# A change to a kernel

A Trainium2 kernel in Tile for eight cores. Each change is traced through the code before it is run; then its result is given, and at the end why.

## The inputs

From the reference program:

~~~python
kernel_name = 'mk_macaron_d1_jaxref_r4_a3cb0b'
~~~

The reference program's inputs, by name, type and shape, before any split over the cores:

~~~text
L0_attn_x: bfloat16 [2, 2048, 256]
L0_attn_Wq: bfloat16 [256, 256]
L0_attn_bq: bfloat16 [256]
L0_attn_Wk: bfloat16 [256, 1024]
L0_attn_bk: bfloat16 [1024]
L0_attn_Wv: bfloat16 [256, 1024]
L0_attn_bv: bfloat16 [1024]
L0_attn_Wo: bfloat16 [1024, 256]
L0_attn_bo: bfloat16 [256]
L0_attn_Wc: bfloat16 [16, 64]
L0_ffn_W_r: bfloat16 [256, 256]
L0_ffn_W_k: bfloat16 [256, 256]
L0_ffn_W_v: bfloat16 [256, 256]
L0_ffn_mu_r: bfloat16 [256]
L0_ffn_mu_k: bfloat16 [256]
~~~

## The kernel

This version passes the check below.

~~~python
import numpy as np
from concourse import bass, mybir
bf16 = mybir.dt.bfloat16
f32 = mybir.dt.float32
AF = mybir.ActivationFunctionType
OP = mybir.AluOpType
ALL = ("core_a", "core_b", "hbm")
G8 = [list(range(8))]
EPS = 1e-5
def input_shard_spec():
    return {
        "L0_attn_x": ("core_a", None, None),
        "L0_attn_Wq": (None, ALL),
        "L0_attn_bq": (ALL,),
        "L0_attn_Wk": (None, ALL),
        "L0_attn_bk": (ALL,),
        "L0_attn_Wv": (None, ALL),
    }
def _select_table():
    t = np.zeros((8, 32, 8), np.float32)
    for c in range(8):
        b, r = divmod(c, 4)
        for i in range(4):
            k = 4 * i + r - 1
            if k >= 0:
                t[c, k, i] = 1.0
                t[c, 8 * (k // 4) + 4 * b + k % 4, 4 + i] = 1.0
    return t
def kernel(tc, ins, outs):
    nc = tc.nc
    x = ins["L0_attn_x"]
    W = {k: ins["L0_ffn_W_" + k] for k in "rkv"}
    table = nc.inline_tensor(_select_table(), name="halo_select")
    from contextlib import ExitStack
    with ExitStack() as es:
        cst = es.enter_context(tc.sbuf_pool(name="cst", bufs=1))
        sm = es.enter_context(tc.sbuf_pool(name="sm", bufs=8))
        wk = es.enter_context(tc.sbuf_pool(name="wk", bufs=4))
        pp = es.enter_context(tc.sbuf_pool(name="pp", bufs=5))
        ps_o = es.enter_context(tc.psum_pool(name="ps_o", bufs=2))
        es_x = es.enter_context(ExitStack())
        ps_x = es_x.enter_context(tc.psum_pool(name="ps_x", bufs=5))
        es.enter_context(tc.manual_schedule(engines={mybir.EngineType.PE}))
        def const(shape, dt, name):
            return cst.tile(shape, dt, name=name)
        wld = {k: const([128, 2, 256], bf16, "wld_" + k) for k in "rkv"}
        xb = const([128, 4, 256], bf16, "xb")
        xh = const([16, 256], bf16, "xh")
        sel32 = const([32, 8], f32, "sel32")
        mu4 = const([4, 128], bf16, "mu4")
        wq = const([128, 2, 32], bf16, "wq")
        wcp = const([128, 128], bf16, "wcp")
        bqp = const([128, 1], bf16, "bqp")
        bk = const([128, 1], bf16, "bk")
        wkk = const([128, 2, 128], bf16, "wkk")
        wv = const([128, 2, 128], bf16, "wv")
        wo = const([128, 8, 256], bf16, "wo")
        bvc = const([128, 8], bf16, "bvc")
        bo = const([1, 256], bf16, "bo")
        bo2 = const([1, 256], bf16, "bo2")
        one1 = const([1, 128], bf16, "one1")
        xa = [const([128, 8, 256], bf16, f"xa{i}") for i in range(4)]
        yr = [const([128, 8, 128], bf16, f"yr{i}") for i in range(4)]
        og = [const([128, 8, 256], bf16, f"og{i}") for i in range(4)]
        hal = const([32, 256], bf16, "hal")
        qT = [[const([128, 512], bf16, f"qT{b}{i}") for i in range(4)] for b in range(2)]
        kT = [[const([128, 512], bf16, f"kT{b}{i}") for i in range(4)] for b in range(2)]
        V = [[const([128, 4, 2, 65], bf16, f"v{b}{i}") for i in range(4)] for b in range(2)]
        ident = const([128, 128], bf16, "ident")
        mhalf = const([128, 4], f32, "mhalf")
        dummy = const([128, 1], f32, "dummy")
        wz = const([128, 512], bf16, "wz")
        nc.vector.memset(wz[:], 0.0)
        nc.vector.memset(ident[:], 1.0)
        nc.vector.memset(mhalf[:], -0.5)
        for b in range(2):
            for i in (1, 2, 3):
                nc.vector.memset(kT[b][i][:], 0.0)
        nc.scalar.dma_start(out=wld["k"][:], in_=W["k"].rearrange("(a p) c -> p a c", p=128))
        nc.scalar.dma_start(out=xh[:], in_=x[0].rearrange("(k p) f -> k p f", p=128)[:, 127, :])
        for z, k in enumerate("kr"):
            nc.scalar.dma_start(out=mu4[2 * z:2 * z + 2, :], in_=ins["L0_ffn_mu_" + k].rearrange("(a p) -> a p", p=128))
        pid = nc.sync.partition_id()
        rr = nc.sync.snap(pid % 4) if hasattr(nc.sync, "snap") else pid % 4
        xv = x[0].rearrange("(i q p) f -> q p i f", i=4, q=4, p=128)
        nc.sync.dma_start(out=xb[:, 0, :], in_=xv[bass.ds(rr, 1), :, 0, :].rearrange("o p f -> (o p) f"))
        nc.sync.dma_start(out=wld["r"][:], in_=W["r"].rearrange("(a p) c -> p a c", p=128))
        nc.sync.dma_start(out=sel32[:], in_=table[bass.ds(pid, 1), :, :].rearrange("o p f -> (o p) f"))
        nc.sync.dma_start(out=wld["v"][:], in_=W["v"].rearrange("(a p) c -> p a c", p=128))
        nc.sync.dma_start(out=xb[:, 1:4, :], in_=xv[bass.ds(rr, 1), :, 1:4, :].rearrange("o p i f -> (o p) i f"))
        warm_t = ps_x.tile([128, 512], f32, tag="warm", bufs=1, name="warm")
        def warm(n, cols=512, out=None):
            for _ in range(n):
                nc.tensor.matmul((warm_t[:] if out is None else out)[:, 0:cols], lhsT=wz[:, 0:128], rhs=wz[:, 0:cols], start=True, stop=True,
                                 skip_group_check=True)
        warm(4)
        nc.gpsimd.affine_select(out=ident[:], in_=ident[:], pattern=[[-1, 128]], compare_op=OP.is_equal,
                                fill=0.0, base=0, channel_multiplier=1)
        nc.gpsimd.memset(wcp[:], 0.0)
        nc.gpsimd.memset(bqp[:], 0.0)
        wcT = const([128, 144], bf16, "wcT")
        wko = const([128, 2, 144], bf16, "wko")
        nc.gpsimd.memset(wcT[:, 128:144], 0.0)
        nc.gpsimd.memset(wko[:, :, 128:144], 0.0)
        nc.gpsimd.memset(one1[:], 1.0)
        for b in range(2):
            for i in range(4):
                nc.gpsimd.memset(V[b][i][:, :, :, 64:65], 1.0)
        nc.scalar.activation(dummy[:], mhalf[:, 0:1], AF.Exp)
        nc.sync.dma_start(out=wkk[:], in_=ins["L0_attn_Wk"].rearrange("(a p) c -> p a c", p=128))
        nc.sync.dma_start(out=wcp[16:32, 0:64], in_=ins["L0_attn_Wc"][:, :])
        nc.sync.dma_start(out=wcp[80:96, 64:128], in_=ins["L0_attn_Wc"][:, :])
        nc.sync.dma_start(out=wq[:], in_=ins["L0_attn_Wq"].rearrange("(a p) c -> p a c", p=128))
        bq_ = ins["L0_attn_bq"].rearrange("(h p o) -> h p o", h=2, o=1)
        nc.sync.dma_start(out=bqp[0:16, :], in_=bq_[0])
        nc.sync.dma_start(out=bqp[64:80, :], in_=bq_[1])
        nc.sync.dma_start(out=bk[:], in_=ins["L0_attn_bk"].rearrange("(p o) -> p o", o=1))
        nc.sync.dma_start(out=wv[:], in_=ins["L0_attn_Wv"].rearrange("(a p) c -> p a c", p=128))
        nc.sync.dma_start(out=bvc[:], in_=ins["L0_attn_bv"].rearrange("(a p) -> p a", p=128))
        nc.sync.dma_start(out=wo[:], in_=ins["L0_attn_Wo"].rearrange("(a p) c -> p a c", p=128))
        nc.sync.dma_start(out=bo[:], in_=ins["L0_attn_bo"].rearrange("(o f) -> o f", o=1))
        cc = es.enter_context(tc.collective(
            replica_groups=G8, sems=18,
            shared_outs=[t[:] for t in xa + yr + og] + [hal[:]]))
        sems = list(cc.sems)
        def bcast(dst, src, **kw):
            s = sems.pop(0)
            inc = cc.remote_dma_broadcast_einops(dst, src, remote_sem=s, **kw)
            cc.wait_inc(s, inc, acquire=[dst])
        x_open = [True]
        clock = [0.0]
        there = {}
        def arrive(i):
            there[i] = clock[0] + 3.4
        early = [True]
        def psum(shape, dt, name):
            if x_open[0]:
                return ps_x.tile(shape, dt, tag="x", name=name)
            return ps_o.tile(shape, dt, tag="o", name=name)
        def copy_out(dst, src):
            if early[0]:
                nc.scalar.copy(dst, src)
            else:
                nc.vector.tensor_copy(dst, src)
        def ln_stats(src, n, between=None):
            st = sm.tile([n, 6], f32, name="st", tag="st")
            nc.vector.bn_stats(st[:], src)
            if between is not None:
                between()
            mv = sm.tile([n, 2], f32, name="mv", tag="mv")
            nc.vector.bn_aggr(mv[:], st[:])
            ve = sm.tile([n, 1], f32, name="ve", tag="ve")
            nc.vector.tensor_scalar(ve[:], mv[:, 1:2], EPS, None, op0=OP.add)
            rs = sm.tile([n, 1], f32, name="rs", tag="rs")
            nc.gpsimd.tensor_tensor(rs[:], ve[:], mhalf[:n, 0:1], op=OP.pow)
            return mv, rs
        def ln_apply(src, dst, st):
            nc.vector.tensor_scalar(dst, src, st[0][:, 0:1], st[1][:], op0=OP.subtract, op1=OP.mult)
        def transposed(src):
            pt = psum([128, 2, 128], bf16, "ptx")
            for ct in range(2):
                nc.tensor.transpose(pt[:, ct, :], src[:, ct * 128:(ct + 1) * 128], ident[:])
            return pt
        wT = {}
        def ffn(xt, resid, out, halo=None):
            pk = psum([128, 2, 128], f32, "pk")
            for s in range(2):
                if s == 1 and halo is not None:
                    halo()
                for jt in range(2):
                    for ct in range(2):
                        nc.tensor.matmul(pk[:, jt, :], lhsT=wT["k"][s][:, ct, jt * 128:(jt + 1) * 128],
                                         rhs=xt[:, ct, 1 - s:129 - s], start=(s == 0 and jt == 0 and ct == 0),
                                         stop=(s == 1 and ct == 1), skip_group_check=True)
            rk = wk.tile([128, 2, 128], bf16, name="rk", tag="rk")
            if early[0]:
                nc.scalar.activation(rk[:], pk[:], AF.Relu)
            else:
                nc.vector.tensor_scalar(rk[:], pk[:], 0.0, None, op0=OP.max)
            if not early[0]:
                yield 0.55, 0
            pr = psum([128, 256], f32, "pr")
            n = 0
            for s in range(2):
                for ct in range(2):
                    nc.tensor.matmul(pr[:], lhsT=xt[:, ct, 1 - s:129 - s], rhs=wT["r"][s][:, ct, :],
                                     start=(n == 0), stop=(n == 3))
                    n += 1
            if early[0]:
                yield 0.8
            k2 = wk.tile([128, 2, 128], bf16, name="k2", tag="k2")
            nc.vector.tensor_tensor(k2[:], rk[:], rk[:], op=OP.mult)
            th = wk.tile([128, 256], f32, name="th", tag="th")
            nc.scalar.activation(th[:], pr[:], AF.Tanh, scale=0.5)
            if not early[0]:
                yield 0.55, 1.0
            pv = psum([128, 256], f32, "pv")
            for jt in range(2):
                nc.tensor.matmul(pv[:], lhsT=k2[:, jt, :], rhs=wT["v"][:, jt, :], start=(jt == 0), stop=(jt == 1))
            if early[0]:
                yield 0.3
            u = wk.tile([128, 256], f32, name="u", tag="u")
            nc.vector.scalar_tensor_tensor(u[:], th[:], 1.0, pv[:], op0=OP.add, op1=OP.mult)
            nc.vector.tensor_tensor(out, u[:], resid, op=OP.add)
        xnh = const([16, 256], bf16, "xnh")
        xt1 = [const([128, 2, 129], bf16, f"xt1_{i}") for i in range(4)]
        x1 = [const([128, 256], f32, f"x1_{i}") for i in range(4)]
        def stage1(i, st=None):
            if st is None:
                st = ln_stats(xb[:, i, :], 128)
                yield 0, 2.0, 0.7
            xn = wk.tile([128, 256], bf16, name="xn", tag="xn")
            ln_apply(xb[:, i, :], xn[:], st)
            if not early[0]:
                yield 0, 0.6, 0.4
            pt = transposed(xn)
            if early[0]:
                yield 0.1
            (nc.vector.tensor_copy if i == 0 else copy_out)(xt1[i][:, :, 1:129], pt[:])
            yield 0.1, 0.8
            yield from ffn(xt1[i], xb[:, i, :], x1[i][:])
            st = ln_stats(x1[i][:], 128)
            if early[0]:
                yield 0
            else:
                yield 0.3, 2.3, 1.7
            xn2 = wk.tile([128, 256], bf16, name="xn2", tag="xn")
            ln_apply(x1[i][:], xn2[:], st)
            if not early[0]:
                yield 0, 0.6, 0.4
            pt = transposed(xn2)
            if early[0]:
                yield 0.1
            xs = wk.tile([128, 2, 128], bf16, name="xs", tag="xs")
            copy_out(xs[:], pt[:])
            bcast(xa[i][:], xs[:].rearrange("p a t -> p (a t)"), repeat="R p f -> S p R f")
            arrive(i)
        sel = const([32, 8], bf16, "sel")
        muf = const([128, 2, 2], f32, "muf")
        omu = const([128, 2, 2], f32, "omu")
        wT["v"] = const([128, 2, 256], bf16, "wvT")
        for k in "kr":
            wT[k] = (const([128, 2, 256], bf16, f"w{k}T1"), const([128, 2, 256], bf16, f"w{k}T2"))
        def weight_t(k):
            pt = ps_x.tile([128, 2, 256], bf16, tag="x", name="pt")
            for ct in range(2):
                for dt_ in range(2):
                    nc.tensor.transpose(pt[:, ct, dt_ * 128:(dt_ + 1) * 128],
                                        wld[k][:, dt_, ct * 128:(ct + 1) * 128], ident[:])
            return pt
        es_d = ExitStack()
        es_d.enter_context(tc.manual_schedule(engines={mybir.EngineType.PE, mybir.EngineType.DVE}))
        if True:
            ptk = weight_t("k")
            pm = ps_x.tile([128, 4], bf16, tag="x", name="pm")
            nc.tensor.transpose(pm[:], mu4[:], ident[0:4, 0:4])
            def mixing():
                nc.vector.tensor_copy(muf[:].rearrange("p a b -> p (a b)"), pm[:])
                nc.vector.tensor_scalar(omu[:], muf[:], -1.0, 1.0, op0=OP.mult, op1=OP.add)
            sth = ln_stats(xh[:], 16)
            st0 = ln_stats(xb[:, 0, :], 128, mixing)
            s1 = [stage1(i, None if i else st0) for i in range(4)]
            for s, m_ in ((0, muf), (1, omu)):
                for ct in range(2):
                    nc.scalar.activation(wT["k"][s][:, ct, :], ptk[:, ct, :], AF.Copy, scale=m_[:, 0, ct:ct + 1])
            warm(1)
            ptr = weight_t("r")
            for ct in range(2):
                nc.scalar.activation(wT["r"][1][:, ct, :], ptr[:, ct, :], AF.Copy, scale=omu[:, 1, ct:ct + 1])
            nc.vector.tensor_copy(sel[:], sel32[:])
            ln_apply(xh[:], xnh[:], sth)
            ph = ps_x.tile([128, 2, 4], f32, tag="x", name="ph")
            for ct in range(2):
                nc.tensor.matmul(ph[:, ct, :], lhsT=xnh[:, ct * 128:(ct + 1) * 128], rhs=sel[0:16, 0:4],
                                 start=True, stop=True)
            warm(1, 256)
            next(s1[0])
            for i in range(4):
                nc.vector.tensor_copy(xt1[i][:, :, 0:1], ph[:, :, i:i + 1])
            next(s1[0])
            ptv = weight_t("v")
            nc.scalar.mul(wT["v"][:], ptv[:], 0.25)
            nc.vector.tensor_tensor(wT["r"][0][:], ptr[:], muf[:, 1, :].unsqueeze(2).to_broadcast([128, 2, 256]), op=OP.mult)
        next(s1[1])
        next(s1[0])
        next(s1[0])
        wkT = const([128, 2, 128], bf16, "wkT")
        wcomb = const([128, 2, 128], bf16, "wcomb")
        bcomb = const([128, 1], f32, "bcomb")
        bkc = const([128, 1], f32, "bkc")
        def prep_q():
            pq = psum([128, 3, 128], bf16, "pq")
            for ct in range(2):
                nc.tensor.transpose(pq[:, ct, :], wkk[:, ct, :], ident[:])
            nc.tensor.transpose(pq[:, 2, :], wcp[:], ident[:])
            nc.scalar.copy(wkT[:], pq[:, 0:2, :])
            nc.scalar.copy(wcT[:, 0:128], pq[:, 2, :])
            yield
            pw = psum([128, 2, 128], f32, "pw")
            for ct in range(2):
                nc.tensor.matmul(pw[:, ct, :], lhsT=wkT[:, ct, :], rhs=wcT[:, 0:128], start=True, stop=True)
            nc.scalar.copy(wko[:, :, 0:128], pw[:])
            pb = psum([128, 2], f32, "pb")
            for s_ in range(2):
                nc.tensor.matmul(pb[:, s_:s_ + 1], lhsT=wcT[:, 16 * s_:16 * s_ + 128], rhs=bk[:], start=True, stop=True)
            nc.scalar.copy(wcomb[:], pw[:])
            nc.gpsimd.tensor_copy(wcomb[:].rearrange("p a (h d) -> p a h d", h=2)[:, :, :, 0:16],
                                  wq[:].rearrange("p a (h d) -> p a h d", h=2))
            nc.scalar.activation(bcomb[:], pb[:, 0:1], AF.Identity, bias=bqp[:])
            nc.scalar.copy(bkc[:], pb[:, 1:2])
        Y = [const([128, 8, 128], bf16, f"Y{i}") for i in range(4)]
        rec = const([128, 2, 8, 4], f32, "rec")
        def project(b, i):
            if not x_open[0]:
                while i not in there:
                    yield 0, 0.5
                if there[i] > clock[0]:
                    yield 0, there[i] - clock[0]
            xv_ = xa[i][:].rearrange("p r (a t) -> p a r t", a=2)
            halves = ((0, 2), (2, 4)) if (b, i) == (0, 0) else ((0, 4),)
            for z0, z1 in halves:
                zs = slice(128 * z0, 128 * z1)
                p_ = psum([128, 128 * (z1 - z0)], f32, "pqk")
                for ct in range(2):
                    nc.tensor.matmul(p_[:], lhsT=wcomb[:, ct, :], rhs=xv_[:, ct, 4 * b + z0:4 * b + z1, :],
                                     start=(ct == 0), stop=(ct == 1))
                nc.vector.tensor_scalar(qT[b][i][:, zs], p_[:], bcomb[:], None, op0=OP.add)
                if i == 0:
                    p_ = psum([128, 128 * (z1 - z0)], f32, "pk0")
                    for ct in range(2):
                        nc.tensor.matmul(p_[:], lhsT=wko[:, ct, 16:144], rhs=xv_[:, ct, 4 * b + z0:4 * b + z1, :],
                                         start=(ct == 0), stop=(ct == 1))
                    nc.scalar.activation(kT[b][i][:, zs], p_[:], AF.Identity, bias=bkc[:])
            if i == 0:
                yield 1.06, 0
            else:
                nc.sync.dma_start(out=kT[b][i][0:80, :], in_=qT[b][i][16:96, :])
                yield 0.55, 0, 0.7
            p_ = psum([128, 4, 128], f32, "pvv")
            for q in range(4):
                for ct in range(2):
                    nc.tensor.matmul(p_[:, q, :], lhsT=xv_[:, ct, 4 * b + q, :], rhs=wv[:, ct, :],
                                     start=(ct == 0), stop=(ct == 1))
            (nc.scalar.copy if i == 0 else nc.vector.tensor_copy)(
                V[b][i][:, :, :, 0:64], p_[:].rearrange("p q (h l) -> p q h l", h=2))
            yield 0.55, 0, 0.6
        def fold_bv():
            pb = psum([1, 256], f32, "pbo")
            for kt in range(8):
                nc.tensor.matmul(pb[:], lhsT=bvc[:, kt:kt + 1], rhs=wo[:, kt, :], start=(kt == 0), stop=(kt == 7))
            bof = const([1, 256], f32, "bof")
            nc.vector.tensor_tensor(bof[:], pb[:], bo[:], op=OP.add)
            nc.gpsimd.tensor_copy(bo[:], bof[:])
            nc.gpsimd.tensor_tensor(bo2[:], bof[:], bo[:], op=OP.subtract)
            yield 1.1, 0
        def out_proj(po, yT, kts=range(8)):
            for kt in kts:
                nc.tensor.matmul(po[:], lhsT=yT[:, kt, :], rhs=wo[:, kt, :], start=(kt == 0), stop=False)
            if kts[-1] == 7:
                nc.tensor.matmul(po[:], lhsT=one1[:], rhs=bo[:], start=False, stop=False)
                nc.tensor.matmul(po[:], lhsT=one1[:], rhs=bo2[:], start=False, stop=True)
        def finalize(i):
            tail = i == 3
            yT = wk.tile([128, 8, 128], bf16, name="yT", tag="yT")
            if tail:
                pts = [psum([128, 4, 128], bf16, "pty") for _ in range(2)]
                for z in range(2):
                    for kt in range(4):
                        nc.tensor.transpose(pts[z][:, kt, :], yr[i][:, 4 * z + kt, :], ident[:])
                nc.scalar.copy(yT[:, 0:4, :], pts[0][:])
                nc.vector.tensor_copy(yT[:, 4:8, :], pts[1][:])
                warm(3, 256, tail_t)
            else:
                for z in range(2):
                    if z:
                        yield 0.35, 0.3
                    pt = psum([128, 4, 128], bf16, "pty")
                    for kt in range(4):
                        nc.tensor.transpose(pt[:, kt, :], yr[i][:, 4 * z + kt, :], ident[:])
                    nc.vector.tensor_copy(yT[:, 4 * z:4 * z + 4, :], pt[:])
            yield 0.35, 0.9
            po = psum([128, 256], f32, "po")
            if tail:
                out_proj(po, yT)
            else:
                for z in range(3):
                    if z:
                        yield 0.45, 0, 0, True
                    out_proj(po, yT, [(0, 1, 2), (3, 4, 5), (6, 7)][z])
            x2 = wk.tile([128, 256], f32, name="x2", tag="x2")
            nc.vector.tensor_tensor(x2[:], po[:], x1[i][:], op=OP.add)
            st = ln_stats(x2[:], 128)
            if tail:
                warm(10, 256, tail_t)
            else:
                yield 0.45, 2.0, 1.0
            xn3 = wk.tile([128, 256], bf16, name="xn3", tag="xn3")
            ln_apply(x2[:], xn3[:], st)
            bcast(hal[8 * i:8 * i + 8, :], xn3[127:128, :], repeat="R p f -> S (R p) f")
            sent = clock[0]
            yield 0, 1.0, 0.4
            pt = transposed(xn3)
            xt = wk.tile([128, 2, 129], bf16, name="xt3", tag="xt3")
            copy_out(xt[:, :, 1:129], pt[:])
            if tail:
                warm(2, 256, tail_t)
            yield 0.2, 1.5
            def halo():
                ph = psum([128, 2, 1], f32, "ph3")
                n = 8 * (i + 1)
                for ct in range(2):
                    nc.tensor.matmul(ph[:, ct, :], lhsT=hal[0:n, ct * 128:(ct + 1) * 128],
                                     rhs=sel[0:n, 4 + i:5 + i], start=True, stop=True)
                nc.vector.tensor_copy(xt[:, :, 0:1], ph[:])
                if tail:
                    warm(2, 256, tail_t)
            ob = wk.tile([128, 256], bf16, name="ob", tag="ob")
            if not tail:
                while clock[0] < sent + 3.4:
                    yield 0, sent + 3.4 - clock[0], 0
                halo()
                yield 0.05, 0.6
            yield from ffn(xt, x2[:], ob[:], halo=halo if tail else None)
            for z in range(2 if tail else 1):
                ps = slice(64 * z, 64 * z + 64) if tail else slice(0, 128)
                bcast(og[i][ps, :, :], ob[ps, :], repeat="R p f -> S p R f")
                for b in range(2):
                    (nc.scalar if tail and b else nc.sync).dma_start(
                        out=outs[0][b, 512 * i:512 * i + 512, :].rearrange("(r p) f -> p r f", p=128)[ps],
                        in_=og[i][ps, 4 * b:4 * b + 4, :])
        steps = [(b, g, p) for i in range(4) for b in range(2) for g in (2 * i, 2 * i + 1)
                 for p in [g] + list(range(g))]
        S_t, P_t, acc_t = {}, {}, {}
        def qk(t):
            b, g, p = steps[t]
            S = S_t[t] = ps_s.tile([128, 2, 512], f32, tag="S", name="S")
            for kt in range(2):
                d = 128 if (p == g and kt == 1) else 0
                ki, kq = divmod(2 * p + kt, 4)
                for h in range(2):
                    hs = slice(64 * h, 64 * h + 64)
                    nc.tensor.matmul(S[:, h, 256 * kt:256 * kt + 256 - d],
                                     lhsT=kT[b][ki][hs, kq * 128:(kq + 1) * 128],
                                     rhs=qT[b][g // 2][hs, 256 * (g % 2) + d:256 * (g % 2) + 256],
                                     start=True, stop=True)
        def softexp(t):
            b, g, p = steps[t]
            S = S_t.pop(t)
            P = P_t[t] = pp.tile([128, 2, 512], bf16, tag="P", name="P")
            n = 384 if p == g else 512
            nc.scalar.activation(P[:, :, 0:n], S[:, :, 0:n], AF.Exp, scale=0.125)
            if p == g:
                Pd = P[:].rearrange("p h (k c) -> p h k c", k=2)[:, :, :, 0:128]
                nc.gpsimd.affine_select(out=Pd, in_=Pd, pattern=[[0, 2], [0, 2], [1, 128]], compare_op=OP.is_ge,
                                        fill=0.0, base=0, channel_multiplier=-1)
        units = [(b, g) for i in range(4) for b in range(2) for g in (2 * i, 2 * i + 1)]
        whole = set(units[:4] + units[-1:])
        def av(t):
            b, g, p = steps[t]
            P = P_t.pop(t)
            first, last = p == g, p == (g - 1 if g else 0)
            full = (b, g) in whole
            if first:
                z0 = units.index((b, g)) % 2
                acc_t[(b, g)] = [ps_a.tile([128, 2, 2, 65], f32, tag=f"acc{z}", name=f"acc{z}")
                                 for z in ([z0] if full else [0, 1])]
            acc = acc_t[(b, g)]
            for kt in range(2):
                ki, kq = divmod(2 * p + kt, 4)
                for h in range(2):
                    for qb in range(2):
                        if first and kt == 1 and qb == 0:
                            continue
                        col = 256 * kt + 128 * qb - (128 if first and kt == 1 else 0)
                        for z in range(len(acc)):
                            zs = slice(0, 128) if full else slice(64 * z, 64 * z + 64)
                            nc.tensor.matmul(acc[z][:, h, qb, :], lhsT=P[zs, h, col:col + 128],
                                             rhs=V[b][ki][zs, kq, h, :],
                                             start=(first and kt == 0 and h == 0 and qb == 0),
                                             stop=(last and kt == 1), skip_group_check=True)
            if last:
                if full:
                    u = acc[0]
                else:
                    lo = wk.tile([128, 2, 2, 65], f32, name="lo", tag="lo")
                    nc.vector.tensor_copy(lo[:], acc[0][:])
                    u = wk.tile([128, 2, 2, 65], f32, name="su", tag="su")
                    nc.vector.tensor_tensor(u[:], lo[:], acc[1][:], op=OP.add)
                rc = rec[:, b, g, :].rearrange("p (h q) -> p h q", h=2)
                nc.vector.reciprocal(rc, u[:, :, :, 64])
                i = g // 2
                s0 = 4 * b + 2 * (g % 2)
                nc.vector.tensor_tensor(
                    Y[i][:, s0:s0 + 2, :].rearrange("p q (h l) -> p h q l", h=2), u[:, :, :, 0:64],
                    rc.unsqueeze(3).to_broadcast([128, 2, 2, 64]), op=OP.mult)
        def hop(task):
            for c in task:
                return c
            return None
        def drain(task):
            for _ in task:
                pass
        pq_ = prep_q()
        hop(pq_)
        hop(s1[1])
        hop(s1[1])
        hop(s1[0])
        drain(pq_)
        hop(s1[1])
        hop(s1[2])
        hop(s1[1])
        hop(s1[0])
        hop(s1[0])
        hop(s1[2])
        hop(s1[1])
        hop(s1[2])
        hop(s1[2])
        hop(s1[2])
        warm(1, 256)
        proj = {(b, i): project(b, i) for i in range(4) for b in range(2)}
        hop(s1[1])
        hop(s1[1])
        hop(proj[(0, 0)])
        es_x.close()
        x_open[0] = False
        ps_s = es.enter_context(tc.psum_pool(name="ps_s", bufs=2, reuse_waits="tile"))
        ps_a = es.enter_context(tc.psum_pool(name="ps_a", bufs=1, reuse_waits="tile"))
        qk(0)
        softexp(0)
        class Task:
            def __init__(self, gen, due, ready=0.0):
                self.gen, self.due, self.ready = gen, due, ready
        first_step = {}
        for t, (b, g, p) in enumerate(steps):
            first_step.setdefault((b, g // 2), t)
        tasks = [Task(proj[(b, i)], first_step[(b, i)] - 5) for i in range(1, 4) for b in range(2)]
        tasks += [Task(s1[2], -100), Task(s1[3], first_step[(0, 3)] - 10), Task(fold_bv(), 40)]
        tasks.sort(key=lambda k: k.due)
        act_end = [0.0, 0.0]
        sends, starts = {}, {}
        def run(task):
            c = hop(task.gen)
            if c is None:
                tasks.remove(task)
                return
            cost, wait, dve, hold = c + (0, 0.5, False)[len(c) - 1:] if isinstance(c, tuple) else (c, 0, 0.5, False)
            alone[0] = task if hold else None
            clock[0] += cost + (0.22 if cost else 0)
            vec[0] = max(vec[0], clock[0]) + dve
            task.ready = clock[0] + wait
        def background(t):
            if t > len(steps) - 4:
                return
            tasks.sort(key=lambda k: k.due)
            while True:
                for task in [alone[0]] if alone[0] else tasks:
                    if task.ready <= clock[0] and (clock[0] < act_end[1] and vec[0] < clock[0] + 0.7 or task.due - t < 8 and clock[0] < act_end[1] + 0.3):
                        run(task)
                        break
                else:
                    return
        held = []
        there[0] = there[1] = 0.0
        vec = [0.0]
        alone = [None]
        for t in range(len(steps)):
            b, g, p = steps[t]
            if t + 1 < len(steps):
                b1, g1, p1 = steps[t + 1]
                if p1 == g1 and g1 % 2 == 0:
                    while alone[0]:
                        run(alone[0])
                    drain(s1[g1 // 2])
                    drain(proj[(b1, g1 // 2)])
                clock[0] = max(clock[0], act_end[0])
                qk(t + 1)
                clock[0] += 0.33
            if t:
                softexp(t)
            if t == 0:
                hop(proj[(0, 0)])
                clock[0] += 0.55
            if t == 1:
                hop(proj[(1, 0)])
                clock[0] += 1.06
            act_end = [act_end[1], max(act_end[1], clock[0] - 0.33) + (0.69 if p == g else 0.91)]
            for i in sends.pop(t, ()):
                bcast(yr[i][:], Y[i][:], rearrange="R p S f -> S p R f")
                tasks.append(Task(finalize(i), [64, 72, 1000][i], clock[0] + 2.6))
            if t:
                hold = steps[t - 1][1] == steps[t - 1][2] and steps[t - 1][:2] not in whole
                if hold and t > 1:
                    background(t)
                for a_ in held + ([] if hold else [t - 1]):
                    clock[0] = max(clock[0], act_end[0] + 0.2)
                    av(a_)
                    clock[0] += 0.27
                    ub, ug, up = steps[a_]
                    if up == max(ug - 1, 0):
                        vec[0] = max(vec[0], clock[0]) + (0.45 if (ub, ug) in whole else 1.1)
                held = [t - 1] if hold else []
                if t == 1:
                    early[0] = False
                    hop(proj[(1, 0)])
                    hop(proj[(0, 1)])
                    clock[0] += 1.1
                if t == 2:
                    es_d.close()
                bb, gg, pp_ = steps[t - 1]
                if bb == 1 and gg % 2 == 1 and pp_ == gg - 1 and gg < 7:
                    sends[t + 2] = [gg // 2]
                if not hold and t > 1:
                    background(t)
        av(len(steps) - 1)
        bcast(yr[3][:], Y[3][:], rearrange="R p S f -> S p R f")
        tasks.sort(key=lambda k: k.due)
        for task in tasks:
            drain(task.gen)
        tail_t = ps_s.tile([128, 2, 512], f32, tag="S", name="tail_t")[:, 0, :]
        warm(10, 256, tail_t)
        early_tail = True
        drain(finalize(3))
~~~

## The check

Each version is built for the chip and then run in the instruction-level simulator with its race detector on. The run must end, and the outputs must be finite and agree with the reference within bounds. A version can fail by a data race, a semaphore race, a deadlock, NaN or inf, wrong values, a read of memory that it has not written, or a refusal by the build. The simulator fills memory that was never written with NaN and refuses most reads of bytes that still belong to an earlier tile. Tile gives a tile its slot at its first write; tiles of one tag take their slots in the order in which the code first writes them, while other ready work may be reordered; a deadlock over slots is found when the kernel is built.

## Change 1, to the kernel above

~~~diff
--- before.py
+++ after.py
@@ -604,7 +604,7 @@
                     hop(proj[(1, 0)])
                     hop(proj[(0, 1)])
                     clock[0] += 1.1
-                if t == 2:
+                if t == 8:
                     es_d.close()
                 bb, gg, pp_ = steps[t - 1]
                 if bb == 1 and gg % 2 == 1 and pp_ == gg - 1 and gg < 7:
~~~

### Trace

1. The diff has one hunk: `if t == 2:` becomes `if t == 8:` in front of `es_d.close()`. `es_d` holds `tc.manual_schedule(engines={PE, DVE})`. No buffer, bank, semaphore, tag, shape or index is edited. What changes is how long DVE instructions keep the order of the code; PE stays manual through `es` in any case.

2. Is t = 8 reached, and is the close run once? Each (b, g) unit has `[g] + list(range(g))`, so g+1 steps; g = 0..7 gives 36 per b, 72 in all. The close sits under `if t:`, so it runs once, at t = 8, with 63 trips left.

3. Which code moves under DVE order? It is everything from the close point of t = 2 to that of t = 8. Steps 0..2 are b=0 (g=0, then g=1 twice), 3..5 are b=1, 6..8 are (0,2,2), (0,2,0), (0,2,1). The DVE work is therefore the ends of the first units in `av`, plus the background: `project` of i = 1, 2, 3 as it becomes due, `stage1` for i = 2 and 3, and perhaps `fold_bv`. `clock`, `vec`, `there` and `tasks` are Python values that do not depend on `es_d`, so the emitted code order is unchanged.

4. Can a fixed DVE order deadlock? It would need a DVE instruction that waits on something produced, or a slot freed, only by later code. The rotating tags are checked in turn.
   - `ps_o` tag "o", 2 slots: after `early[0] = False`, `pk` is read by `rk` before the yield, `pr` by `th` before the yield, `pv` by `u` with no yield between. `pqk` and `pvv` in `project` are read before their yields, and `ptx` by `copy_out` at once. At most one tile is open between two tasks.
   - `po`, which stays open over yields in `finalize`, needs a later look at step 6.

5. `wk`, 4 slots per tag: `xn` lives over one yield in `stage1`. Only s1[2] and s1[3] remain, so two are live at most; the same bound holds for `rk`, `k2` and `th`. `sm`, 8 slots: one `st`/`mv`/`ve`/`rs` set per task is live. No old tile has its last reader after the code that needs its slot.

6. Does `finalize(0)` enter the region? Step 5 is (1,1,0); `av(5)` runs at t = 6 and sets `sends[8] = [0]`. At t = 8 the `bcast(yr[0]...)` is emitted before the close, and the task is appended. Step 7 is (0,2,0), not diagonal, so `hold` is False and `background(8)` runs after the close. The first instruction of `finalize(0)` thus falls outside the DVE order.

7. Attention banks: `ps_a` has one slot each for acc0 and acc1. Units 0..3 are `whole` and alternate z0 = 0, 1, 0, 1. Unit 2, step 3, is first written by `av(3)` at t = 4; unit 0's `reciprocal` and `tensor_tensor` were emitted at t = 1. Unit (0,2) opens both accumulators in `av(6)`, held until t = 8, after unit 3's reads emitted at t = 6. `S` has two slots: `qk(t+1)` reuses that of t-1, whose exp was emitted on the previous trip. `P` has 5 slots, and at most three are pending.

8. Could cores wait on each other? DVE may now stall on a `qT` add whose PSUM needs `xa[i]` from eight cores. `project` goes on only when `i` is in `there`, set by `arrive(i)` after that core's own `bcast`; `there[1]` is forced to 0, but s1[1] was advanced ahead of the loop, and PE keeps this order before and after the change. Every core emits the same order, so each send precedes in code any DVE instruction that waits on it. The chain leads only backwards.

9. Are orderings lost? A manual order on an engine fixes its sequence; dependence tracking still sees each `nc.vector` access. The Vector page of the Trainium skill warns that DVE order alone does not make a read-after-write safe, so those waits must remain. The same scope already covers dependent chains such as `bn_stats`, `bn_aggr`, `tensor_scalar` in `ln_stats`, and the accumulator ends up to t = 2.

10. Values: operands and arithmetic are identical, and no new bytes are read. The late close can cost time, since a stalled DVE instruction blocks later ready ones.

11. Weighing: the riskiest point is a DVE wait on a slot or a remote tile that later code would release. The read of each PSUM tile before its yield, and `while i not in there`, close it. The forecast is a pass.

Verdict before the run: it passes the check (chance of passing: 90 in 100).

### Result

The version deadlocked.

~~~text
concourse.bass_interp.DeadlockException: Deadlock detected!
Core 0, ins I-488, BassTilePoolBoundary (release boundary of pool ps_x) from kernel.py::524 deadlocked waiting for instruction I-573, InstTensorScalarPtr from kernel.py::203 to complete in instruction I-488
Core 0, ins I-488, BassTilePoolBoundary (release boundary of pool ps_x) from kernel.py::524 deadlocked waiting for instruction I-2821, BassTileRelease from test.py::544 to start in instruction I-488
Core 0, ins I-489, BassTilePoolBoundary (alloc boundary of pool ps_s) from kernel.py::526 deadlocked waiting for instruction I-488, BassTilePoolBoundary (release boundary of pool ps_x) from kernel.py::524 to start in instruction I-489
Core 0, ins I-492, BassTilePoolBoundary (alloc boundary of pool ps_a) from kernel.py::527 deadlocked waiting for instruction I-488, BassTilePoolBoundary (release boundary of pool ps_x) from kernel.py::524 to start in instruction I-492
Core 0, ins I-496, InstMatmult from kernel.py::442 deadlocked waiting for instruction I-489, BassTilePoolBoundary (alloc boundary of pool ps_s) from kernel.py::526 to complete in instruction I-496
Core 0, ins I-497, InstMatmult from kernel.py::442 deadlocked waiting for instruction I-489, BassTilePoolBoundary (alloc boundary of pool ps_s) from kernel.py::526 to complete in instruction I-497
Core 0, ins I-497, InstMatmult from kernel.py::442 deadlocked waiting for instruction I-496, InstMatmult from kernel.py::442 to start in instruction I-497
Core 0, ins I-498, InstMatmult from concourse/kernels/
~~~

## Trying a fix

The release boundary of `ps_x`, line 524, waits for I-573 at line 203, the `scalar_tensor_tensor` that writes `u` and reads `pv`. Five hops leave `s1[2]` at the early `yield 0.3`: its `pv` lies in `ps_x`, but `u` is not emitted when `es_x.close()` comes. The first `background` that can resume it is that of t = 2. Before it, `av(0)` at t = 1 emits a reciprocal on an accumulator of `ps_a`, and the allocation of `ps_a` waits for that release (I-492 on I-488). The old close at t = 2 preceded `background(2)`, so `u` could be scheduled ahead; `if t == 8:` pins it behind the reciprocal, closing a cycle. The message is cut at its end. The read can be emitted before `es_x.close()`. One more hop there supplies it and keeps the longer DVE order; `s1[0]` and `s1[1]` are finished, `s1[3]` unstarted.

~~~diff
--- before.py
+++ after.py
@@ -522,4 +522,5 @@
         hop(s1[1])
         hop(proj[(0, 0)])
+        hop(s1[2])
         es_x.close()
         x_open[0] = False
~~~

The added hop emits `u`, the residual add and the statistics of `s1[2]`, then stops at `yield 0` with no PSUM tile open. Every reader of `ps_x` then precedes the first use of `ps_a` in the DVE order. No send, slot or semaphore is added; `st`, `mv`, `ve` and `rs` fit their eight slots. The emission points of later background tasks shift slightly, and another cycle among DVE, `ps_o` and the fixed PE order could have been hidden. Their reads precede their yields, so a pass is likely. Chance of passing: 87 in 100.

The patched version passed the check.

The patch cures the fault for the check: the run confirms that the read of `pv` before `es_x.close()` breaks the cycle with the DVE order kept to t = 8, though the patched version was not run on a chip. It fixes `u`, the residual add and the statistics of `s1[2]` ahead of the loop's DVE work, so that freedom is given up. "Their reads precede their yields" is false for `po`, which `finalize` holds open over yields, after `es_d` has closed.

## Why change 1 failed

The rule that decides the case comes from the pool boundaries: pools opened after a close on the closed pool's bytes wait for every last read of the closed pool, so in a manual order no such read may stand behind work that needs the new pools. Before the change the end of the manual DVE scope at t = 2, ahead of `background(2)`, protected the read. With the close at t = 8 the read also stands behind a second such link: the `qT` add of `hop(proj[(1, 0)])` at t = 1, whose matmuls follow `qk(0)` in the PE order, and `qk(0)` needs `ps_s`.

On a chip. The build stops while the instructions are being ordered, so no program exists and nothing reaches a chip.

The trace in hindsight. Step 4 went wrong by omission: "`pv` by `u` with no yield between" and its list of tag "o" slots hold for tiles allocated after `early[0] = False`. It took every tile in the region to be one of these, and never asked what was open in `ps_x` at `es_x.close()`. Before that close the stops of `s1[2]` are three in `stage1`, then `yield 0.8` and `yield 0.3`, and the code hops it five times. `Task(s1[2], -100)` shows that the read comes later. Step 3 put `s1[2]` in the region but not its pending PSUM read.

Step 8's "The chain leads only backwards" is false: the boundary before `ps_s` and `ps_a` waits forward for that read. Step 7 counted the slots inside `ps_a` and of `S` correctly but left out the boundary at which those pools open. Step 11's "The read of each PSUM tile before its yield" is false for that `pv`; the patched version makes the read come before the close, not before the yield. Step 10 saw only time lost when DVE blocks. The counts of step 2 (72 steps, 63 trips) and the `sends[8]` of step 6 hold.

To carry over. When a manual engine order is kept open for longer, look for generators suspended across a pool close: a later-emitted last read of the closing pool must not stand, in that engine's order, behind work that needs the pools opened after the close on its bytes, directly or through another engine's order.
